# A change to a kernel

A Trainium2 kernel in raw Bass. Each change is traced through the code before it is run; then its result is given, and at the end why.

## The inputs

The reference program's inputs, by name, type and shape:

~~~text
x: float32 [4, 512, 256]
ctx_1024: float32 [4, 512, 256]
mask_SxS2_bk1: bool [512, 512]
L0_xattn_Wq: float32 [256, 256]
L0_xattn_bq: float32 [256]
L0_xattn_Wk: float32 [256, 256]
L0_xattn_bk: float32 [256]
L0_xattn_Wv: float32 [256, 256]
L0_xattn_bv: float32 [256]
L0_xattn_Wo: float32 [256, 256]
L0_xattn_bo: float32 [256]
L0_ffn_W1: float32 [8, 256, 1024]
L0_ffn_b1: float32 [8, 1024]
L0_ffn_W2: float32 [8, 1024, 256]
L0_ffn_b2: float32 [8, 256]
L0_ffn_Wr: float32 [256, 8]
L0_ffn_br: float32 [8]
L1_xattn_wq_w: float32 [256, 1024]
L1_xattn_wq_b: float32 [1024]
L1_xattn_wk_w: float32 [256, 1024]
L1_xattn_wk_b: float32 [1024]
L1_xattn_wv_w: float32 [256, 1024]
L1_xattn_wv_b: float32 [1024]
L1_xattn_mk: float32 [1, 128, 1024]
L1_xattn_mv: float32 [1, 128, 1024]
L1_xattn_wo_w: float32 [1024, 256]
L1_xattn_wo_b: float32 [256]
L1_ffn_qweights: int32 [6, 256, 256]
L1_ffn_scales: float32 [6, 256, 16]
L1_ffn_biases: float32 [6, 256]
L1_ffn_lora_a: float32 [6, 32, 256]
L1_ffn_lora_b: float32 [6, 256, 32]
L1_ffn_ln_gamma: float32 [3, 256]
L1_ffn_ln_beta: float32 [3, 256]
~~~

## The kernel

This version passes the check below. Parts that the changes do not touch are left out, as marked.

~~~python
from contextlib import ExitStack
import concourse.bass as bass
from concourse import mybir
F32 = mybir.dt.float32
F32R = mybir.dt.float32r
BF16 = mybir.dt.bfloat16
I32 = mybir.dt.int32
U32 = mybir.dt.uint32
U8 = mybir.dt.uint8
ALU = mybir.AluOpType
ACT = mybir.ActivationFunctionType
AX = mybir.AxisListType.X
P = 128
B, S, D = 4, 512, 256
# ... lines 15 to 27 left out
PAIRS = H1 // 2
KT1 = NT + 1
NLIN, LR, GROUP = 6, 32, 16
# ... lines 31 to 37 left out
class Count:
    def __init__(self, sem, per, before=0, first=0):
        self.sem, self.per, self.before, self.first = sem, per, before, first
# ... lines 41 to 47 left out
    def wait_apart(self, eng, b, n, met, at):
        value = self.at(b, n)
        if not isinstance(value, int):
            value = eng.to_reg(value)
        eng.wait_ge(met, at)
        eng.wait_ge(self.sem, value)
def attention0(nc, x_all, A, held):
    with ExitStack() as ctx:
# ... lines 56 to 99 left out
        STEPS = (("query", "score", "score", "times_v", "maximum"),
                 ("key", "maximum", "score", "maximum", "score", "maximum"),
                 ("maximum", "score", "maximum", "score", "times_v", "maximum"),
                 ("maximum", "score", "maximum", "score", "maximum"),
                 ("maximum", "score", "maximum", "score", "times_v", "maximum"),
                 ("maximum", "score", "maximum", "score", "maximum"),
                 ("score", "score", "turn", "times_v"),
                 ("sums", "score", "score", "rows"))
        PARTS = len(STEPS)
        N_MAX = G0 * NT
        def steps(g, j, ahead):
            for what in STEPS[j]:
                if what in ("query", "key") and (g % 2 or g and not ahead):
                    continue
                if what == "rows" and (g != 1 or not ahead):
# ... lines 115 to 117 left out
                if what in ("maximum", "turn") and g + 1 >= NG0 and not ahead:
                    continue
                yield what
        FILLS = {"query": 1, "key": 1, "maximum": 1, "turn": 1, "rows": NT, "sums": 1}
        DVE_FILLS = {"maximum": 1, "rows": NT, "sums": 1}
# ... lines 123 to 233 left out
        def _(act):
# ... lines 235 to 256 left out
            def turn(b, ahead):
                fill = Fill()
                for g in range(NG0):
                    for j in range(PARTS):
                        heads = 0
                        for what in steps(g, j, ahead):
# ... lines 263 to 269 left out
                            elif what == "score":
# ... lines 271 to 273 left out
                            elif what == "times_v" and j == 0 and g:
# ... lines 275 to 286 left out
        def _(dve):
# ... lines 288 to 325 left out
            def maximum(b, fill, i):
# ... lines 327 to 335 left out
            def normalize(b, fill, freed, g):
# ... lines 337 to 343 left out
            def turn(b, ahead):
                fill = Fill()
                freed = 0
                for g in range(NG0):
                    i = 0
                    for j in range(PARTS):
                        for what in steps(g, j, ahead):
                            freed += DVE_FILLS.get(what, 0)
                            if what == "maximum":
                                maximum(b, fill, i)
# ... lines 354 to 356 left out
                            elif what == "rows":
                                turned_rows(b, fill)
                            elif what == "sums":
                                normalize(b, fill, freed, g - 1)
# ... lines 361 to 368 left out
                normalize(b, fill, freed + 1, NG0 - 1)
# ... lines 370 to 407 left out
            for i in range(N_MAX):
                maximum(-1, fill, i)
# ... lines 410 to 415 left out
        def _(pe):
# ... lines 417 to 459 left out
            def maximum(b, banks, g, i):
# ... lines 461 to 474 left out
            def score(b, g, j, i):
# ... lines 476 to 487 left out
            def times_v(b, g, kt):
                exp_done.wait(pe, b, PARTS * g + 2 * kt + 2)
                if kt == 0 and g:
                    o_read.wait(pe, b, g)
                for i in range(G0):
                    h = G0 * g + i
                    mm = pe.matmul(p_o[SLOT * i:SLOT * (i + 1), :], v[:, kt, h, :],
                                   probs[:, (2 * kt + i // 2) % 4, i % 2, :], start=(kt == 0), stop=(kt == NT - 1))
                mm.then_inc(pv_done.sem, 1)
            def turn(b, ahead):
# ... lines 498 to 500 left out
                for g in range(NG0):
                    i = 0
                    for j in range(PARTS):
                        head = 0
                        for what in steps(g, j, ahead):
                            if what in ("query", "key"):
                                project(b, banks, g // 2 + 1, ("query", "key").index(what))
                            elif what == "maximum":
                                maximum(b, banks, g + 1, i)
# ... lines 510 to 512 left out
                            elif what == "score":
                                score(b, g, j, head)
                                head += 1
                            elif what == "times_v" and j:
                                times_v(b, g, j // 2 - 1)
                            elif what == "times_v" and g:
                                times_v(b, g - 1, NT - 1)
                            elif what == "sums":
                                spread_sums(b, banks, g - 1)
                            elif what == "rows":
                                turn_rows(b, banks)
                times_v(b, NG0 - 1, NT - 1)
# ... lines 525 to 548 left out
            for i in range(N_MAX):
                maximum(-1, banks, NG0, i)
# ... lines 551 to 571 left out
def mixture_attention1(nc, x_all, A, held):
    with ExitStack() as ctx:
# ... lines 574 to 595 left out
        probs = sb("probs", [P, KT1, 2, S])
# ... lines 597 to 599 left out
        e_xn_t = o_norm[:, 0:4].rearrange("p (u c) n -> p u c n", u=2)
        zeros = o_norm[:, 4:7].rearrange("p a n -> p (a n)")
        xn = o_norm[:, PAIRS - 2:PAIRS, :].rearrange("p a (t d) -> p (a t) d", d=D)
        v = sb("v", [P, 2, NT, 2 * P])
        scrap = sb("o_raw", [P, 2, S])
        o_raw = scrap
        v_rows = v[:].rearrange("p g t d -> p (g t d)")
        e_rows = v_rows[:, 0:RING * TT * D].rearrange("p (r t d) -> p r t d", r=RING, t=TT)
        rows_t = o_raw[:].rearrange("p a (c n) -> p a c n", c=DC)
        small = o_raw[:].rearrange("p a n -> p (a n)")
        before = small[:, 0:P]
        expert_id, one_hot, logits, shifted, e_exps = (
            small[:, P * i:P * (i + 1)].rearrange("p (t e) -> p t e", e=E) for i in range(1, 6))
        tile_id, past = (small[:, P * i:P * i + TILES * E].rearrange("p (t e) -> p t e", e=E) for i in range(6, 8))
        hidden = probs[:, NT].rearrange("p i (c n) -> p (i c) n", n=CT)
        small_2 = probs[:, NT].rearrange("p i n -> p (i n)")
        upto = small_2[:, 0:4 * N_TILES * E].rearrange("p (k t e) -> p k t e", k=2, e=E)
        place = small_2[:, 4 * N_TILES * E:5 * N_TILES * E].rearrange("p (t e) -> p t e", e=E)
        over, steps_of = (small_2[:, at:at + E * STEPS_OF].rearrange("p (e k) -> p e k", e=E)
                          for at in (5 * N_TILES * E, 5 * N_TILES * E + E * STEPS_OF))
        yb = sb("yb", [P, RING * (TT + 1) * D])
        y = yb[:, 0:RING * TT * D].rearrange("p (r t d) -> p r t d", r=RING, t=TT)
        b2 = yb[:, RING * TT * D:RING * (TT + 1) * D].rearrange("p (r d) -> p r d", r=RING)
        wo = yb[:, 0:PAIRS * D].rearrange("p (a d) -> p a d", d=D)
        slot, gate, owner = sb("slot", [P, N_TILES], U32), sb("gate", [P, N_TILES]), sb("owner", [P, TILES], I32)
        wr = sb("wr", [P, DC, E])
        br = sb("br", [P, E])
        ident = sb("ident", [P, P])
        ones = sb("ones", [P, P])
        minus_half = sb("minus_half", [P, NT])
        e_stats = sb("e_stats", [P, N_TILES, 6])
        e_mean_var = sb("e_mean_var", [P, N_TILES, 2])
        e_rstd = sb("e_rstd", [P, N_TILES])
        top = sb("top", [P, N_TILES])
        e_total = sb("e_total", [P, N_TILES])
        chosen = sb("chosen", [P, N_TILES])
        ends = sb("ends", [P, 2, 2 * E])
        first = sb("first", [P, E])
        slot_f = sb("slot_f", [P, N_TILES])
        owner_f = sb("owner_f", [P, TILES])
        b1 = sb("b1", [P, RING, FC])
        ctx_t = sb("ctx_t", [P, DC, S])
        xn_t = sb("xn_t", [P, DC, S])
        stats = sb("stats", [P, NT, 6])
        mean_var = sb("mean_var", [P, NT, 2])
        rstd = sb("rstd", [P, NT])
        hi = sb("hi", [P, 2, S], F32R)
        lo = sb("lo", [P, 2, S], F32R)
        mem_hl = sb("mem_hl", [P, 2, PAIRS, MEM], F32R)
        mem_h1 = sb("mem_h1", [ROWS, 2, PAIRS, MEM], F32R)
        mem_v = sb("mem_v", [P, HD])
        max_ctx = sb("max_ctx", [P, 2 * NT])
        max_mem = sb("max_mem", [P, 2 * NT])
        mx = sb("mx", [P, 2 * NT])
        neg_max = sb("neg_max", [2 * NT, P], F32R)
        recip = sb("recip", [P, S])
        p_s = ps("p_s", [P, 2, 2, S])
        p_os = ps("p_os", [P, 2, S])
        p_m = ps("p_m", [P, 2, S])
        p_o, p_sum = p_os[:, 0, :], p_os[:, 1, :]
        p_h = p_s[:].rearrange("p a i n -> p (a i) n")
        p_y = p_os
        p_t = p_m[:, 0, :].rearrange("p (c n) -> p c n", c=DC)
        p_l = p_m[:, 1, 0:N_TILES * E].rearrange("p (t e) -> p t e", e=E)
        p_rank, p_rank_sum = p_y[:, 0, 0:N_TILES * E], p_y[:, 1, 0:N_TILES * E]
        cleared, e_filled, e_consts, e_loaded = sem("cleared"), sem("e_filled"), sem("e_consts"), sem("e_loaded")
        e_stats_done, e_rstd_ready, e_xn_ready = sem("e_stats_done"), sem("e_rstd_ready"), sem("e_xn_ready")
        e_turned_rows, copied, l_full = sem("e_turned_rows"), sem("copied"), sem("l_full")
        shifted_ready, exps_ready, hot_ready = sem("shifted_ready"), sem("exps_ready"), sem("hot_ready")
        ranked, step_done = sem("ranked"), sem("step_done")
        slots_ready, owner_ready, scattered = sem("slots_ready"), sem("owner_ready"), sem("scattered")
        rows_in = [Count(sem(f"rows_in{r}"), 16) for r in range(RING)]
        w_in = [Count(sem(f"w_in{r}"), 64) for r in range(RING)]
        turned = Count(sem("turned"), RING)
        rows_t_ready = Count(sem("rows_t_ready"), RING)
        h_full = Count(sem("h_full"), RING * FC)
        h_ready = Count(sem("h_ready"), RING * FC)
        h_used = Count(sem("h_used"), RING * FC)
        y_ready = Count(sem("y_ready"), RING)
        y_stored = Count(sem("y_stored"), 16 * RING)
# ... lines 680 to 689 stand in the diff
                if what == "value" and (p % 2 or p == PAIRS - 2 and not ahead):
                    continue
                if what == "rows" and (p != PAIRS - 4 or not ahead):
                    continue
                if what == "out" and (p != 1 or not behind):
                    continue
                if not ahead and (what in ("query", "key") and p + BRING >= PAIRS
                                  or what in ("maximum", "turn") and p + RANK >= PAIRS):
                    continue
                yield what
        FILLS = {"query": 1, "key": 1, "maximum": 1, "turn": 1, "value": 1, "rows": NT, "out": 1}
        DVE_FILLS = {"maximum": 1, "value": 1, "rows": NT, "out": 1}
        def fills(kinds, last_p=PAIRS - 1, last_kt=KT1 - 1):
            return sum(kinds.get(w, 0) for p in range(last_p + 1) for kt in range(KT1)
                       if p < last_p or kt <= last_kt for w in steps(p, kt, True, True))
        BEFORE = NT + 2 * BRING + 2 + RANK * (PER_MAX + 1)
        DVE_BEFORE = NT + 2 + RANK * PER_MAX
        PER = fills(FILLS)
        FIRST = NT
        BASE, DVE_BASE = BEFORE - FIRST, DVE_BEFORE - FIRST
        assert PER % 2 == 0
        loaded, filled_s, prep = sem("loaded"), sem("filled"), sem("prep")
        k_first, q_first = sem("k_first"), [sem(f"q_first{p}") for p in range(BRING)]
        mem_in = sem("mem_in")
        ctx_in = Count(sem("ctx_in"), 16, first=1)
        stats_done = Count(sem("stats_done"), 3, first=1)
        rstd_ready = Count(sem("rstd_ready"), 1, first=1)
        xn_ready = Count(sem("xn_ready"), 1, first=1)
        biased = Count(sem("biased"), 1, first=1)
        m_full = Count(sem("m_full"), PER, BASE, first=1)
        m_free = Count(sem("m_free"), fills(DVE_FILLS), DVE_BASE, first=1)
        scaled = sem("scaled")
        hi_ready = Count(sem("hi_ready"), 2 * PAIRS, first=1)
        split_ready = Count(sem("split_ready"), 2 * PAIRS, first=1)
        stacked = Count(sem("stacked"), 16 * 6 * PAIRS, -16 * 6 * BRING, first=1)
        mx_ready = Count(sem("mx_ready"), PAIRS, first=1)
        nm_ready = Count(sem("nm_ready"), PAIRS, first=1)
        nm_in = Count(sem("nm_in"), 16 * PAIRS, first=1)
        s_full = Count(sem("s_full"), KT1 * PAIRS, first=1)
        exp_done = Count(sem("exp_done"), KT1 * PAIRS, first=1)
        pv_done = Count(sem("pv_done"), KT1 * PAIRS, first=1)
        tile_added = Count(sem("tile_added"), NT * PAIRS, first=1)
        summed = Count(sem("summed"), PAIRS, first=1)
        o_read = Count(sem("o_read"), PAIRS, first=1)
        sum_read = Count(sem("sum_read"), PAIRS, first=1)
        norm_ready = Count(sem("norm_ready"), PAIRS, first=1)
        OPENING = (("key", 0), ("values", 0), ("key", 1), ("values", 1), ("key", 2), ("rows", 0), ("query", 0), ("query", 1),
                   ("maxima", 0), ("query", 2), ("maxima", 1))
        OPENING_FILLS = {"values": 1, "rows": NT, "maxima": PER_MAX + 1}
        bqk_ready, wo_in = sem("bqk_ready"), sem("wo_in")
        block = ctx.enter_context(nc.Block())
        class Fill:
            def __init__(self, start=0):
                self.n = start
            def bank(self):
                self.n += 1
                return p_m[:, (BASE + self.n - 1) % 2, :]
        @block.sync
        def _(sp):
            sp.dma_start(wr[:], A["L0_wr"]).then_inc(e_loaded, 16)
            sp.dma_start(br[:], A["L0_br"].partition_broadcast(P)).then_inc(e_loaded, 16)
            for dst, src in ((xn_t[:].rearrange("p c n -> p (c n)"), A["L1_mk"]), (mem_v[:], A["L1_mv"])):
                sp.dma_start(dst, src).then_inc(loaded, 16)
            sp.dma_start(ctx_t[:], A["ctx_t"][0]).then_inc(ctx_in.sem, 16)
            sp.wait_ge(e_filled, 1)
            part = TILES * CT // ZERO_PARTS
            for i in range(ZERO_PARTS):
                sp.dma_start(A["x_slots"][i * part:(i + 1) * part, :].rearrange("(p r) d -> p (r d)", p=P),
                             zeros[:]).then_inc(cleared, 16)
            def load_weights(i, r):
                e = sp.value_load(owner[0:1, bass.ds(i * RING + r, 1)], min_val=0, max_val=E - 1)
                sp.dma_start(w1[:, r, :, :], A["L0_w1"][bass.ds(e, 1)].rearrange("o p c f -> p (o c) f"))\
                  .then_inc(w_in[r].sem, 16)
                sp.dma_start(b1[:, r, :], A["L0_b1"][bass.ds(e, 1)].rearrange("o p c -> p (o c)"))\
                  .then_inc(w_in[r].sem, 16)
                sp.dma_start(b2[:, r, :], A["L0_b2"][bass.ds(e, 1)].rearrange("o p d -> p (o d)"))\
                  .then_inc(w_in[r].sem, 16)
                sp.dma_start(w2[:, r, :, :], A["L0_w2"][bass.ds(e, 1)].rearrange("o p c d -> p (o c) d"))\
                  .then_inc(w_in[r].sem, 16)
            def load_rows(i, r):
# ... lines 770 to 830 left out
        def _(pool):
# ... lines 832 to 876 left out
            def add_tile(b, p, kt):
                if kt > 1:
                    tile_added.wait(pool, b, NT * p + kt - 1)
                pv_done.wait(pool, b, KT1 * p + kt + 1)
                pool.tensor_tensor(probs[:, kt], probs[:, kt - 1], probs[:, kt], ALU.add)\
                    .then_inc(tile_added.sem, 1)
            def turn(b, ahead):
                for p in range(PAIRS):
                    if ahead and p == PAIRS - 5:
                        invert_deviation(b)
                    for kt in range(1, KT1):
# ... lines 888 to 904 left out
        def _(act):
# ... lines 906 to 935 left out
            def exps(b, p, kt):
                s_full.wait(act, b, KT1 * p + kt + 1)
# ... lines 938 to 941 left out
                act.activation(probs[:, kt, :, :], p_s[:, (KT1 * p + kt) % 2, :, :], ACT.Exp).then_inc(exp_done.sem, 1)
            def read_output(b, p):
                pv_done.wait(act, b, KT1 * (p + 1))
                norm_ready.wait(act, b, p - 1)
                act.activation(o_raw[:, p % 2, :], p_o[:], ACT.Copy).then_inc(o_read.sem, 1)
            def turn(b, ahead, behind):
                fill = Fill(0 if behind else FIRST)
                for p in range(PAIRS):
                    for kt in range(KT1):
                        heads = 0
                        for what in steps(p, kt, ahead, behind):
# ... lines 953 to 959 left out
                            elif what == "score":
# ... lines 961 to 963 left out
                            elif what == "times_v" and kt == 0 and (p or behind):
# ... lines 965 to 990 left out
        def _(dve):
# ... lines 992 to 1079 left out
            def begin_norm(b):
                xb = x_all[:, bass.ds((b + 1) * NT, NT), :]
                for t in range(NT):
                    last = dve.bn_stats(stats[:, t, :], xb[:, t, :])
                last.then_inc(stats_done.sem, 1)
                stats_done.wait_apart(dve, b, 3 + 1, prep, 3)
                for t in range(NT):
                    last = dve.bn_aggr(mean_var[:, t, :], stats[:, t, :])
                last.then_inc(stats_done.sem, 1)
                stats_done.wait(dve, b, 3 + 2)
                dve.tensor_scalar(rstd[:], mean_var[:, :, 1], EPS, None, ALU.add).then_inc(stats_done.sem, 1)
            def end_norm(b):
                xb = x_all[:, bass.ds((b + 1) * NT, NT), :]
                rstd_ready.wait(dve, b, 1 + 1)
                for t in range(NT):
                    last = dve.tensor_scalar(xn[:, t, :], xb[:, t, :], mean_var[:, t, 0:1], rstd[:, t:t + 1],
                                             ALU.subtract, ALU.mult)
                last.then_inc(xn_ready.sem, 1)
            def turned_rows(b, fill):
                for t in range(NT):
                    m = fill.bank()
                    m_full.wait(dve, b, fill.n)
                    dve.tensor_copy(xn_t[:, :, P * t:P * (t + 1)],
                                    m[:, 0:D].rearrange("p (c n) -> p c n", c=DC)).then_inc(m_free.sem, 1)
            def values(b, fill, group, half):
                m = fill.bank()
                m_full.wait(dve, b, fill.n)
                cols = bv[:, 2 * P * (group % 4):2 * P * (group % 4 + 1)]
                dve.tensor_tensor(v[:, group % 2, 2 * half:2 * half + 2, :], m.rearrange("p (t d) -> p t d", t=2),
                                  cols.unsqueeze(1).broadcast_to([P, 2, 2 * P]), ALU.add).then_inc(m_free.sem, 1)
            def split(b, p, n, m):
                hi_ready.wait(dve, b, 2 * p + n + 1)
                if n == 0:
                    stacked.wait(dve, b, 16 * 6 * p)
                if isinstance(b, int) and b == 0 and p == BRING:
                    for landed in q_first:
                        dve.wait_ge(landed, 16 * 3)
                    dve.wait_ge(k_first, 16 * 3 * BRING)
                dve.scalar_tensor_tensor(out=lo[:, n, :], in0=m, scalar=bqk[:, n, p % PAIRS:p % PAIRS + 1],
                                         in1=hi[:, n, :].bitcast(F32), op0=ALU.add, op1=ALU.subtract)\
                   .then_inc(split_ready.sem, 1)
            def maximum(b, fill, i):
                m = fill.bank()
                m_full.wait(dve, b, fill.n)
                head, t = i // (NT + 1), i % (NT + 1)
                if t < NT:
                    dve.tensor_reduce(max_ctx[:, NT * head + t:NT * head + t + 1], m, AX, ALU.max)\
                       .then_inc(m_free.sem, 1)
                else:
                    dve.tensor_reduce(max_mem[:, NT * head:NT * (head + 1)],
                                      m.rearrange("p (t n) -> p t n", n=MEM), AX, ALU.max)\
                       .then_inc(m_free.sem, 1)
            def join_maxima(b, done):
                m_free.wait(dve, b, done)
                dve.tensor_tensor(mx[:], max_ctx[:], max_mem[:], ALU.max).then_inc(mx_ready.sem, 1)
            def turn_maxima(b, fill, p):
                m = fill.bank()
                m_full.wait(dve, b, fill.n)
                nm_in.wait(dve, b, 16 * p)
                dve.tensor_scalar(neg_max[:], m[0:2 * NT, 0:P], -1.0, None, ALU.mult)\
                   .then_inc(nm_ready.sem, 1)
            def normalize(b, p):
                norm_ready.wait(dve, b, p)
                summed.wait(dve, b, p + 1)
                dve.reciprocal(recip[:], p_sum[:]).then_inc(sum_read.sem, 1)
                sum_read.wait(dve, b, p + 1)
                o_read.wait(dve, b, p + 1)
                dve.tensor_tensor(o_norm[:, p % PAIRS, :], o_raw[:, p % 2, :], recip[:], ALU.mult).then_inc(norm_ready.sem, 1)
            def add_output(b, fill, t, back):
                m = fill.bank()
                if t == 0:
                    biased.wait(dve, b, 1 - back)
                m_full.wait(dve, b, fill.n)
                xb = x_all[:, bass.ds((b - back) * NT, NT), :]
                dve.tensor_tensor(xb[:, t, :], xb[:, t, :], m[:, 0:D], ALU.add).then_inc(m_free.sem, 1)
            def turn(b, ahead, behind):
                fill = Fill(0 if behind else FIRST)
                freed = 0 if behind else FIRST
                for p in range(PAIRS):
                    i = half = 0
# ... lines 1160 to 1166 stand in the diff
                            elif what == "maximum":
                                maximum(b, fill, i)
                                i += 1
                                if i == PER_MAX:
                                    join_maxima(b, freed)
                            elif what == "turn":
                                turn_maxima(b, fill, p + RANK)
                            elif what == "value":
                                values(b, fill, p // 2 + 1, half)
                                half += 1
                            elif what == "rows":
                                turned_rows(b, fill)
                            elif what in ("query", "key"):
                                split(b, p + BRING, ("query", "key").index(what), fill.bank())
                    if ahead and p == PAIRS - 6:
                        begin_norm(b)
                    if ahead and p == PAIRS - 5:
                        end_norm(b)
                if not ahead:
                    normalize(b, PAIRS - 1)
                    for t in range(NT):
                        add_output(b, fill, t, 0)
            def open_split(n, p, at, order, freed):
                if freed:
                    dve.wait_ge(*freed)
                m = fill.bank()
                hi_ready.wait(dve, -1, 2 * PAIRS + order + 1)
                dve.scalar_tensor_tensor(out=lo[:, at, :], in0=m, scalar=bqk[:, n, p:p + 1],
                                         in1=hi[:, at, :].bitcast(F32), op0=ALU.add, op1=ALU.subtract)\
                   .then_inc(split_ready.sem, 1)
            dve.wait_ge(mem_in, 16 * 3)
            fill = Fill(PER - BASE)
            for what, p in OPENING:
                if what == "key":
                    open_split(1, p, 1, p, (k_first, 16 * 3 * p) if p else None)
                elif what == "values":
                    values(-1, fill, 4, p)
                elif what == "rows":
                    combine(0)
                    dve.wait_ge(combined, NT)
                    begin_norm(-1)
                    end_norm(-1)
                    turned_rows(-1, fill)
                elif what == "query":
                    open_split(0, p, p % 2, BRING + p,
                               ((k_first, 16 * 3 * BRING) if p == 1 else (q_first[p - 2], 16 * 3)) if p else None)
                    if p == 0:
                        combine(1)
                    elif p == 1:
                        combine(2)
                        combine(3)
                        dve.wait_ge(combined, N_TILES)
                else:
                    for i in range(PER_MAX):
                        maximum(-1, fill, i)
                    join_maxima(-1, m_free.per - DVE_BASE + DVE_BEFORE - (RANK - 1 - p) * PER_MAX)
                    turn_maxima(-1, fill, PAIRS + p)
            turn(0, True, False)
            with dve.Fori(1, B - 1) as b:
                turn(b, True, True)
            turn(B - 1, False, True)
        @block.tensor
        def _(pe):
            def turn_tokens(u):
                pe.wait_ge(e_xn_ready, u + 1)
                if u >= 2:
                    pe.wait_ge(copied, u - 1)
                for t in range(NT):
                    for c in range(DC):
                        mm = pe.transpose(p_h[:, 2 * (u % 2) + c, P * t:P * (t + 1)],
                                          xn_all[:, NT * u + t, P * c:P * (c + 1)], ident[:])
                mm.then_inc(e_turned_rows, 1)
            def score_rows(u):
                pe.wait_ge(copied, u + 1)
                for t in range(NT):
                    for c in range(DC):
                        mm = pe.matmul(p_l[:, NT * u + t, :], e_xn_t[:, u % 2, c, P * t:P * (t + 1)], wr[:, c, :],
                                       start=(c == 0), stop=(c == DC - 1))
                mm.then_inc(l_full, 1)
            pe.wait_ge(e_consts, 1)
# ... lines 1247 to 1270 left out
                                h_ready.wait(pe, i, n - 3)
                            for k in range(DC):
                                mm = pe.matmul(p_h[:, c % 4, 0:CT], w1[:, r, k, P * c:P * (c + 1)],
                                               rows_t[:, r % 2, k, :], start=(k == 0), stop=(k == DC - 1))
                            mm.then_inc(h_full.sem, 1)
                        if c >= 2:
                            d = c - 2
                            h_ready.wait(pe, i, FC * r + d + 1)
                            if d == 0 and r:
                                y_ready.wait(pe, i, r)
                            for t in range(TT):
                                mm = pe.matmul(p_y[:, t, 0:D], hidden[:, d % 4, P * t:P * (t + 1)], w2[:, r, d, :],
                                               start=(d == 0), stop=(d == FC - 1))
                            mm.then_inc(h_used.sem, 1)
                y_ready.wait(pe, i, RING)
            class Banks(Fill):
                def __init__(self, b, start=0, freed=0):
                    super().__init__(start)
                    self.b, self.freed, self.readers = b, freed, []
                def free(self, count=m_free, n=None):
                    if len(self.readers) >= 2:
                        before, at = self.readers[-2]
                        before.wait(pe, self.b, at)
                    if n is None:
                        self.freed += 1
                        n = self.freed
                    self.readers.append((count, n))
                    return self.bank()
            def done(mm):
                mm.then_inc(m_full.sem, 1)
            def turn_rows(b, banks):
                xn_ready.wait(pe, b, 1 + 1)
                for t in range(NT):
                    m = banks.free()
                    for c in range(DC):
                        mm = pe.transpose(m[:, c * P:(c + 1) * P], xn[:, t, c * P:(c + 1) * P], ident[:])
                    done(mm)
            def project(b, banks, p, n):
                m = banks.free(split_ready, 2 * p + n + 1)
                if p == PAIRS:
                    if n == 0:
                        m_free.wait(pe, b, banks.freed)
                    else:
                        ctx_in.wait(pe, b, 16 + 16)
                w, src = ((wq, xn_t), (wk, ctx_t))[n]
                at = P * (p % PAIRS)
                for c in range(DC):
                    mm = pe.matmul(m, w[:, c, at:at + P], src[:, c, :], start=(c == 0), stop=(c == DC - 1))
                done(mm)
            def values(b, banks, group, half):
                m = banks.free()
                at = 2 * P * (group % 4)
                for i in range(2):
                    t = 2 * half + i
                    for c in range(DC):
                        mm = pe.matmul(m[:, 2 * P * i:2 * P * (i + 1)], ctx_t[:, c, P * t:P * (t + 1)],
                                       wv[:, c, at:at + 2 * P], start=(c == 0), stop=(c == DC - 1))
                done(mm)
            def maximum(b, banks, p, i):
                head, t = i // (NT + 1), i % (NT + 1)
                s = 2 * (p % HELD) + head
                m = banks.free()
                if i == 0:
                    if not isinstance(b, int) or b >= 0:
                        stacked.wait(pe, b, 16 * 6 * (p + 1))
                if i == 0 and isinstance(b, int) and (b < 0 or b == 0 and p == RANK):
                    pe.wait_ge(k_first, 16 * 3 * BRING)
                    pe.wait_ge(q_first[p % PAIRS], 16 * 3)
                if t < NT:
                    done(pe.matmul(m, q_hh[:, s, P * t:P * (t + 1)], k_hl[:, s, :], start=True, stop=True))
                else:
                    for t in range(NT):
                        mm = pe.matmul(m[:, MEM * t:MEM * (t + 1)], q_hh[:, s, P * t:P * (t + 1)],
                                       mem_hl[:, head, p % PAIRS, :], start=True, stop=True)
                    done(mm)
            def turn_maxima(b, banks, p):
                m = banks.free(nm_ready, p + 1)
                mx_ready.wait(pe, b, p + 1)
                done(pe.transpose(m[0:2 * NT, 0:P], mx[:], ident[:]))
            def score(b, p, kt, i):
# ... lines 1351 to 1357 stand in the diff
                    first, second = (t[:, s, P * kt:P * (kt + 1)] for t in (k_hl, k_h1))
                else:
                    first, second = (t[:, i, p, :] for t in (mem_hl, mem_h1))
                pe.matmul(p_s[:, n % 2, i, :], first, q_hh[:, s, :], start=True, stop=False)
                mm = pe.matmul(p_s[:, n % 2, i, :], second, q_lm[:, s, :], start=False, stop=True)
                if i == 1:
                    mm.then_inc(s_full.sem, 1)
            def times_v(b, p, kt):
                exp_done.wait(pe, b, KT1 * p + kt + 1)
                if kt == 0:
                    o_read.wait(pe, b, p)
                for i in range(2):
                    if kt < NT:
                        vh = v[:, p // 2 % 2, kt, P * (p % 2) + DK * i:P * (p % 2) + DK * (i + 1)]
                    else:
                        vh = mem_v[:, P * (p % PAIRS) + DK * i:P * (p % PAIRS) + DK * (i + 1)]
                    mm = pe.matmul(p_o[DK * i:DK * (i + 1), :], vh, probs[:, kt, i, :],
                                   start=(kt == 0), stop=(kt == KT1 - 1))
                mm.then_inc(pv_done.sem, 1)
            def total(b, p):
                tile_added.wait(pe, b, NT * (p + 1))
                sum_read.wait(pe, b, p)
                for i in range(2):
                    mm = pe.matmul(p_sum[DK * i:DK * (i + 1), :], ones[:, 0:DK], probs[:, NT, i, :], start=True, stop=True)
                mm.then_inc(summed.sem, 1)
            def project_out(b, banks, t):
                m = banks.free()
                if t == 0:
                    norm_ready.wait(pe, b, 0)
                for p in range(PAIRS):
                    mm = pe.matmul(m[:, 0:D], o_norm[:, p, P * t:P * (t + 1)], wo[:, p, :],
                                   start=(p == 0), stop=(p == PAIRS - 1))
                done(mm)
            def turn(b, ahead, behind):
                nm_ready.wait(pe, b, RANK)
                banks = Banks(b) if behind else Banks(b, FIRST, FIRST)
                m_free.wait(pe, b, banks.freed)
                for p in range(PAIRS):
                    i = half = 0
                    for kt in range(KT1):
                        head = 0
                        for what in steps(p, kt, ahead, behind):
                            if what in ("query", "key"):
                                project(b, banks, p + BRING, ("query", "key").index(what))
                            elif what == "maximum":
                                maximum(b, banks, p + RANK, i)
                                i += 1
                            elif what == "turn":
                                turn_maxima(b, banks, p + RANK)
                            elif what == "score":
# ... lines 1408 to 1416 stand in the diff
                            elif what == "total" and (p or behind):
                                total(b, p - 1)
                            elif what == "out":
                                project_out(b, banks, kt - 1)
# ... lines 1421 to 1427 stand in the diff
                assert not ahead or (banks.n == m_full.per and banks.freed == m_free.per)
            def open_project(n, p, order):
                m = banks.free(split_ready, 2 * PAIRS + order + 1)
                w, src = ((wq, xn_t), (wk, ctx_t))[n]
                for c in range(DC):
                    mm = pe.matmul(m, w[:, c, P * p:P * (p + 1)], src[:, c, :], start=(c == 0), stop=(c == DC - 1))
                done(mm)
            pe.wait_ge(held.loaded, held.LOADS)
            pe.wait_ge(mem_in, 16 * 3)
            pe.wait_ge(scaled, 1)
            ctx_in.wait(pe, -1, 16 + 16)
            banks = Banks(-1, m_full.per - BASE, m_free.per - DVE_BASE)
            for what, p in OPENING:
                if what == "key":
                    open_project(1, p, p)
                elif what == "values":
                    values(-1, banks, 4, p)
                elif what == "rows":
                    turn_rows(-1, banks)
                elif what == "query":
                    if p == 0:
                        m_free.wait(pe, -1, banks.freed)
                    open_project(0, p, BRING + p)
                else:
                    for i in range(PER_MAX):
                        maximum(-1, banks, PAIRS + p, i)
                    turn_maxima(-1, banks, PAIRS + p)
            pe.wait_ge(wo_in, 16)
            turn(0, True, False)
            with pe.Fori(1, B - 1) as b:
                turn(b, True, True)
            turn(B - 1, False, True)
def feed_forward1(nc, x_all, A, held):
    with ExitStack() as ctx:
        def sb(name, shape, dt=F32):
            return ctx.enter_context(nc.sbuf_tensor("f1_" + name, shape, dt))
        def ps(name, shape, dt=F32):
            return ctx.enter_context(nc.psum_tensor("f1_" + name, shape, dt))
        def sem(name):
            return ctx.enter_context(nc.semaphore("f1_" + name))
        BLOCKS = NLIN // 2
        quant = sb("quant", [P, NLIN, DC, D], I32)
        scale = sb("scale", [P, NLIN, DC, D])
        lora_a, lora_b = sb("lora_a", [LR, NLIN, D]), sb("lora_b", [LR, NLIN, D])
        w = sb("w", [P, NLIN, DC, D])
        bias = sb("bias", [P, NLIN, D])
        gamma, beta = sb("gamma", [P, BLOCKS, DC]), sb("beta", [P, BLOCKS, DC])
        ident = sb("ident", [P, P])
        minus_half = sb("minus_half", [P, NT])
        h = sb("h", [P, B, NT, D])
        h_t = sb("h_t", [P, B, DC, S])
        y = sb("y", [P, B, NT, D])
        y_t = sb("y_t", [P, B, DC, S])
        stats = sb("stats", [P, B, NT, 6])
        mean_var = sb("mean_var", [P, B, NT, 2])
        rstd = sb("rstd", [P, B, NT])
        p_t = ps("p_t", [P, 2, DC, S])
        p_y = ps("p_y", [P, 2, NT, D])
        STEPS = [(blk, second, u) for blk in range(BLOCKS) for second in range(2) for u in range(B)]
        FIRST_LOADS, LOADS = 16 * 4, 16 * 5
        cleared, consts, first_in, loaded = sem("cleared"), sem("consts"), sem("first_in"), sem("loaded")
        dequant, lora_full, w_ready = sem("dequant"), sem("lora_full"), sem("w_ready")
        stats_done, rstd_ready = sem("stats_done"), sem("rstd_ready")
        h_ready, y_ready = sem("h_ready"), sem("y_ready")
        t_full, t_read, lin_full, lin_read = sem("t_full"), sem("t_read"), sem("lin_full"), sem("lin_read")
        biased, joined, stored = sem("biased"), sem("joined"), sem("stored")
        block = ctx.enter_context(nc.Block())
        def norms_before(blk, u):
            return B * (blk + 1) + u
        @block.sync
        def _(sp):
            for dst, src in ((lora_a[:], A["f1_la"]), (lora_b[:], A["f1_lb"]), (quant[:, 0], A["f1_q"][:, 0]),
                             (scale[:, 0], A["f1_scale"][:, 0])):
                sp.dma_start(dst, src).then_inc(first_in, 16)
            sp.dma_start(bias[:].rearrange("p l d -> p (l d)"), A["f1_bias"].partition_broadcast(P)).then_inc(loaded, 16)
            for dst, src in ((gamma[:], A["f1_gamma"]), (beta[:], A["f1_beta"]), (quant[:, 1:], A["f1_q"][:, 1:]),
                             (scale[:, 1:], A["f1_scale"][:, 1:])):
                sp.dma_start(dst, src).then_inc(loaded, 16)
            for u in range(B):
                sp.wait_ge(lin_read, len(STEPS) - B + u + 1)
# ... lines 1508 to 1511 left out
        def _(pool):
# ... lines 1513 to 1527 left out
            for blk in range(BLOCKS):
# ... lines 1529 to 1533 left out
            for u in range(B):
                pool.wait_ge(biased, B * (BLOCKS - 1) + u + 1)
# ... lines 1536 to 1550 left out
        def _(dve):
# ... lines 1552 to 1587 left out
            for k, (blk, second, u) in enumerate(STEPS):
# ... lines 1589 to 1596 left out
                if blk < BLOCKS - 1:
# ... lines 1598 to 1656 left out
def lay_out(inputs):
    import numpy as np
    a = {k: np.asarray(v) for k, v in inputs.items()}
    def rows(w):
# ... lines 1661 to 1664 left out
    out["mask"] = np.ascontiguousarray(np.stack([rows(mask), rows(np.ascontiguousarray(mask.T))], axis=1))
    turned = lambda w: w.reshape(-1, 4, 4, DH0).transpose(0, 1, 3, 2).reshape(-1, D)
    out["L0_wq"] = rows(turned(a["L0_xattn_Wq"].T))
    out["L0_wk"] = rows(turned(a["L0_xattn_Wk"].T))
    wv = np.zeros((D, H0, SLOT), np.float32)
    wv[:, :, :DH0] = a["L0_xattn_Wv"].T.reshape(D, H0, DH0)
    out["L0_wv"] = rows(wv.reshape(D, H0 * SLOT))
# ... lines 1672 to 1677 left out
    out["L0_wo"] = rows(wo.reshape(H0 * SLOT, D))
# ... lines 1679 to 1681 left out
    out["L0_wr"] = rows(a["L0_ffn_Wr"])
# ... lines 1683 to 1688 left out
    for k in "qk":
        out["L1_w" + k] = rows(paired(a[f"L1_xattn_w{k}_w"]))
    out["L1_wv"] = rows(a["L1_xattn_wv_w"])
    out["L1_wo"] = rows(a["L1_xattn_wo_w"])
# ... lines 1693 to 1726 left out
~~~

## The check

Each version is built for the chip and then run in the instruction-level simulator with its race detector on. The run must end, and the outputs must be finite and agree with the reference within bounds. A version can fail by a data race, a semaphore race, a deadlock, NaN or inf, wrong values, a read of memory that it has not written, or a refusal by the build. The simulator fills memory that was never written with NaN and refuses most reads of bytes that still belong to an earlier tile.

## Change 1, to the kernel above

~~~diff
--- before.py
+++ after.py
@@ -680,10 +680,11 @@
         gathered = [sem(f"gathered{u}") for u in range(B)]
         combined = sem("combined")
         STEPS = (("query", "score", "score", "key", "times_v"),
-                 ("out", "score", "score", "value", "maximum", "maximum", "times_v", "maximum"),
-                 ("out", "maximum", "score", "score", "maximum", "value", "times_v", "maximum"),
-                 ("out", "maximum", "score", "score", "maximum", "times_v", "maximum", "rows"),
-                 ("out", "maximum", "total", "score", "turn", "score", "times_v"))
+                 ("out", "score", "maximum", "value", "maximum", "score", "maximum"),
+                 ("out", "maximum", "score", "value", "maximum", "score", "maximum", "times_v"),
+                 ("out", "maximum", "score", "maximum", "score", "rows", "maximum", "times_v"),
+                 ("out", "maximum", "total", "score", "turn", "score", "normalize"))
+        BLOCKS = {0: (3, 4), 2: (0, 1), 3: (2,)}
         PER_MAX = 2 * (NT + 1)
         def steps(p, kt, ahead, behind):
             for what in STEPS[kt]:
@@ -1160,7 +1161,7 @@
                     for kt in range(KT1):
                         for what in steps(p, kt, ahead, behind):
                             freed += DVE_FILLS.get(what, 0)
-                            if what == "times_v" and kt == 4 and (p or behind):
+                            if what == "normalize" and (p or behind):
                                 normalize(b, p - 1)
                             elif what == "out":
                                 add_output(b, fill, kt - 1, 1)
@@ -1351,7 +1352,7 @@
                 n = KT1 * p + kt
                 if kt == 0 and i == 0:
                     nm_in.wait(pe, b, 16 * (p + 1))
-                if n >= 2 and i == 0:
+                if i == 0:
                     exp_done.wait(pe, b, n - 1)
                 s = 2 * (p % HELD) + i
                 if kt < NT:
@@ -1408,9 +1409,11 @@
                                 score(b, p, kt, head)
                                 head += 1
                             elif what == "times_v" and kt:
-                                times_v(b, p, kt - 1)
+                                for k in BLOCKS[kt]:
+                                    times_v(b, p, k)
                             elif what == "times_v" and (p or behind):
-                                times_v(b, p - 1, KT1 - 1)
+                                for k in BLOCKS[kt]:
+                                    times_v(b, p - 1, k)
                             elif what == "value":
                                 values(b, banks, p // 2 + 1, half)
                                 half += 1
@@ -1421,7 +1424,8 @@
                             elif what == "rows":
                                 turn_rows(b, banks)
                 if not ahead:
-                    times_v(b, PAIRS - 1, KT1 - 1)
+                    for k in BLOCKS[0]:
+                        times_v(b, PAIRS - 1, k)
                     total(b, PAIRS - 1)
                     for t in range(NT):
                         project_out(b + 1, banks, t)
~~~

### Trace

1. The hunks, in order.
 (a) `STEPS`: per-kt work is reordered, the kt=1 `times_v` goes, the kt=4 `times_v` becomes `"normalize"`, and `BLOCKS = {0: (3, 4), 2: (0, 1), 3: (2,)}` is added.
 (b) DVE `turn`: the test for `normalize(b, p - 1)` becomes `what == "normalize"`.
 (c) PE `score`: `exp_done.wait(pe, b, n - 1)` loses `n >= 2`; it guards `p_s`.
 (d) PE `turn`: `times_v` runs over `BLOCKS[kt]`; `probs`, `v`, `p_o`, `pv_done`.
 (e) PE tail: `times_v` for blocks 3 and 4 of the last pair.

2. Counts in (a). Maxima per pair, old: 3+3+3+1 = 10. New: kt=1 three, kt=2 three, kt=3 three, kt=4 one, again 10. `PER_MAX = 2 * (NT + 1)` with NT=4 is 10, so `i == PER_MAX` is met at kt=4 just before `turn`. Scores remain two per kt, values one at kt=1 and one at kt=2, rows one at kt=3, out one at each of kt 1 to 4. So `fills(...)` has the same value at every kt boundary, `PER` is unchanged, and `PER % 2 == 0` and the end assertion hold as before.

3. Do the engines agree on `p_m` banks after the reorder? PE and DVE iterate the same `steps`, and each fill calls `bank()` once. With `rows` now before the last maximum of kt=3, both sides advance NT banks there. DVE's `freed` is raised by `DVE_FILLS` on both kinds, and PE's `banks.freed` by `free()`, in the same order. `join_maxima(b, freed)` still waits for every counted read so far. Part of ACT's loop is left out; its shown `Fill` is driven by the same `steps`.

4. Does the split pair of scores break `exps`? PE uses `head` as i, and `s_full` is incremented only at `i == 1`. In old kt=4 a `turn` already stood between the two scores, so interleaving alters no index. ACT counts `heads`; its body at 961-963 is left out.

5. The order of blocks. For pair p, step 2 issues blocks 0, 1; step 3 issues 2; step 0 of p+1 issues 3, 4. The increments of `pv_done` are therefore still 5p+1, 5p+2, 5p+3, 5p+4, 5p+5 in order, all from PE. `start=(kt == 0)` and `stop=(kt == KT1 - 1)` land on the first and last. Nothing else writes bank `p_o` in between: `total` writes `p_sum`, the other bank of `p_os`.

6. `p_o` reuse. `times_v(b, p, 0)` at step 2 waits `o_read.wait(pe, b, p)`. ACT reads pair p-1 at `what == "times_v" and kt == 0`, a word that STEPS[0] still holds, after `pv_done.wait(act, b, KT1 * (p + 1))`. PE issues block 4 of p-1 in step 0 before it reaches step 2. The read is ordered on both sides.

7. `probs` slots. Could `exps(p+1, kt)` overwrite a block that is now read later? Slots 3 and 4 of pair p are read at step 0 of p+1, while scores 3 and 4 of p+1 are issued after that on PE. The Trainium skill's TensorE page says matmuls start and complete in program order, so `s_full` for (p+1, 3) follows those reads. Slot 0 is read at step 2 of p, slot 1 there too, slot 2 at step 3; all precede step 0 of p+1. This holds for PE's reads.

8. Pool also reads and writes slots: `add_tile` waits `pv_done` at 5p+kt+1, then adds slot kt-1 into kt. Slot 3 is now added after step 0 of p+1 instead of step 4 of p. `exps(p+1, 2)` must come after that add has read slot 2. ACT's waits at 938-941 are left out; the only signal of an add is `tile_added`, and an add's requirement is unchanged by when PE feeds it. `total(p)` stays before the scores of step 4 and waits `tile_added` at NT*(p+1), so slot 4 keeps its order.

9. Can the later adds form a cycle? Middle trip, p=3. At step 0 PE does query, score, score, key, then blocks 3 and 4 of pair 2. Those wait `exp_done` 14 and 15, which ACT gives from scores already issued. The key's bank waits on the reader two fills earlier, the `turn` of pair 2, which DVE does before its `normalize`. Pool then adds 3 and 4 of pair 2, `exps(3, 2)` may go, and `total` at step 4 finds NT*3 = 12 adds. ACT's `read_output(2)` needs `norm_ready` 1 past base +1 = 2 at most, given by DVE in earlier pairs. No cycle appears.

10. The wait in `score`. Formerly the late `times_v(kt=3)` at step 4 waited exp 39 of a turn before the next turn's n=0. With that removed, score n=0 at b≥1 writes `p_s[:, 0]`, last read by exp index 38. The wait is now `exp_done` at 40b-1, meaning 39 exps of the old turn, which includes index 38. For n=1 it is 40b, which includes index 39. Both bank pairs are covered.

11. At b=0 and n=0 the same wait asks for -1. Is that legal? `Count.wait` is left out. `read_output(0, 0)` calls `norm_ready.wait(act, b, p - 1)` with `Count(..., first=1)` and also asks for -1; this is the same class, so a negative request is already something the class handles in the passing version. For a loop value of b, 40b-1 is positive.

12. Negative pair: `times_v(b, -1, 3)` is new. `exp_done` request: -5+3+1 = -1, so 40b-1. `v` index: -1//2%2 = 1, with -1%2 = 1, the second pair of group 3; slot 1. Values of group 1 overwrite that slot at p=0, steps 1 and 2. DVE writes after `m_full` of those fills, which PE issues after step 0's blocks. Generally, at even p the write into the slot of pairs p-2 and p-1 follows block 3 of p-1 in PE order, with completion in order. Closed by `m_full.wait(dve, b, fill.n)`.

13. `normalize` stands last in kt=4, where the old `times_v` stood. At p=1 `out` of t=3 precedes it, and `add_output` waits `m_full` before DVE overwrites `o_norm[:, 0]`. `FILLS` has no such key, so it counts as zero, and `kinds.get` allows that.

14. `rows` at p=PAIRS-4 waits `xn_ready`, produced by `end_norm` after p=PAIRS-5; pool's `invert_deviation` sits after the adds of PAIRS-6, fed at step 0 of PAIRS-5. `project` with `p == PAIRS` still waits `m_free` at `banks.freed`. The earlier first maximum still waits `stacked`.

15. Tail: blocks 3, 4 of the last pair come before `total`, whose wait for adds pool can then meet. `BLOCKS[kt]` is asked for kt 0, 2, 3 only, exactly where `times_v` remains.

16. The riskiest access is score n=0 at a turn's start overwriting `p_s[:, 0]`; it is closed by the unconditional `exp_done.wait(pe, b, n - 1)`. Next is the delayed read of `v`, closed by `m_full`. No fault was found; residual doubt lies in the unseen waits of ACT and Pool. The forecast is a pass.

Verdict before the run: it passes the check (chance of passing: 88 in 100).

### Result

The version passed the check. It also gave the right result on a Trainium2 chip.

## Why change 1 passed

A near version failed with a data race:

~~~text
PsumBankConflict: PSUM bank conflict (core 0): PE WRITE(a1_p_s) and the earlier Activation READ(a1_p_s) both use PSUM bank 0, partitions 0-31, and nothing orders them: the earlier instruction is Activation instruction #374 and engine PE is only synchronized with Activation instructions through #373.
Prior Instruction I-4125 : ACT Activation wait:S[a1_tile_added]>=28 out=[dt.float32@a1_probs_set+3072:[[5120, 128], [1, 1024]]] in=[dt.float32@a1_p_s_set:[[2048, 128], [1, 1024]], 0, 1, 0] func=ActivationFunctionType.Exp  update:S[a1_exp_done]++1
[cut]
~~~

From that version to this one:

~~~diff
--- before.py
+++ after.py
@@ -1353,5 +1353,5 @@
                 if kt == 0 and i == 0:
                     nm_in.wait(pe, b, 16 * (p + 1))
-                if n >= 2 and i == 0:
+                if i == 0:
                     exp_done.wait(pe, b, n - 1)
                 s = 2 * (p % HELD) + i
~~~

The weak place is the first score of a turn after the first. It writes `p_s[:, 0]` at n = 0, where the preceding turn's exponential of block 3 of its last pair read last. With `PAIRS` = 8, inferred since it is not printed, that exponential has index 38.

Before the change, `times_v(b, p, kt - 1)` at kt = 4 waited `exp_done` for 39 exponentials, so the skipped wait at n = 0 did no harm. `BLOCKS` moves block 3 to step 0 of the next pair, where block 4 already stood, behind that score. What remains is score n = 39, which waits for 38 exponentials, and block 2 of the last pair, which also waits for 38. Index 38 is the next one.

The near version's message fits: the Activation reads `a1_p_s` at offset 0 and writes `a1_probs_set+3072`, slot 3 of 1024 elements each; its `S[a1_tile_added]>=28` is 4 × 7, so the last pair of turn 0. PE is synchronized through #373, one short of #374. Dropping `n >= 2` makes n = 0 ask for 40b − 1, which includes index 38. At n = 1 blocks 3 and 4 have already waited for exponential 39.

The deciding rule, that two engines on one PSUM bank and quadrant need an order, is in the message and on the Trainium skill's PSUM page. That page says such a collision errors on the chip; the near version there is not run.

The trace in hindsight. The forecast was right. Step 10 decided it: it found that the moved `times_v` took away the wait for index 38 and that the unconditional wait restores it; the near version's message confirms that pair. 

Its 40 per turn assumes `PAIRS` = 8, which is not printed. Steps 6, 8 and 11 rested on left-out lines: the place of `read_output`, ACT's waits at `exps`, and `Count.wait` given −1. The result settles that the −1 requests build and run, in the simulator and on the chip. The message shows ACT waiting `a1_tile_added` for 28 before refilling slot 3, after all adds of the preceding pair. That supports step 8 for that slot; the printed lines still do not show the wait for slot 2.

To carry over. When a consumer is moved later across a loop's turn boundary, check which waits it carried for other buffers, and whether guards such as `n >= 2` that skip the first trips relied on them.
